# A change to a kernel

A Trainium2 kernel in raw Bass. Each change is traced through the code before it is run; then its result is given, and at the end why.

## The inputs

The reference program's inputs, by name, type and shape:

~~~text
x: float32 [6250, 128]
src: int32 [100000]
dst: int32 [100000]
edge_attr_16: float32 [100000, 16]
edge_type_8: int32 [100000]
edge_weight1: float32 [100000, 1]
L0_gnn_W_l: float32 [128, 128]
L0_gnn_b_l: float32 [128]
L0_gnn_W_r: float32 [128, 128]
L1_gnn_weight: float32 [8, 128, 128]
L1_gnn_bias: float32 [128]
L2_gnn_W: float32 [5, 256, 256]
L2_gnn_w_ih: float32 [768, 256]
L2_gnn_w_hh: float32 [768, 256]
L2_gnn_b_ih: float32 [768]
L2_gnn_b_hh: float32 [768]
L2_gnn_l0_w: float32 [256, 384]
L2_gnn_l0_b: float32 [256]
L2_gnn_l1_w: float32 [128, 256]
L2_gnn_l1_b: float32 [128]
L3_gnn_eW1: float32 [272, 128]
L3_gnn_eb1: float32 [128]
L3_gnn_eW2: float32 [128, 128]
L3_gnn_eb2: float32 [128]
L3_gnn_nW1: float32 [256, 128]
L3_gnn_nb1: float32 [128]
L3_gnn_nW2: float32 [128, 128]
L3_gnn_nb2: float32 [128]
~~~

## The kernel

This version passes the check below. Parts that the changes do not touch are left out, as marked.

~~~python
from contextlib import ExitStack
import concourse.bass as bass
from concourse import mybir
F32 = mybir.dt.float32
I32 = mybir.dt.int32
ALU = mybir.AluOpType
ACT = mybir.ActivationFunctionType
AX = mybir.AxisListType
D = 128
LANES = 125
TILES = 50
NODES = LANES * TILES
PAIRS = TILES // 2
PAIR = 2 * LANES
EDGES = 100000
RELS = 8
ATTR = 16
SLOT = 128
WIDE = TILES * SLOT
COLS = 784
PART = 112
PART_ENDS = [32, *range(PART, 784 + 1, PART)]
PARTS = len(PART_ENDS)
SPARES = SLOT * COLS - EDGES
FULL_LANES, LAST_EDGES = EDGES // COLS, EDGES % COLS
SPLIT = 112
HALF = 4
GROUP = 16
RING = 32
CHUNKS = -(-((EDGES + TILES * (SLOT - 1)) // SLOT) // RING) * RING
TURNS = CHUNKS // RING
AHEAD = 3
PITCH = CHUNKS + HALF
assert (PITCH - CHUNKS) * SLOT >= SPARES
# ... lines 35 to 42 stand in the diff
LATE = 256
LATE_LAYER, LATE_ROUND, LATE_LAST = 44, 34, 32
assert 2 * LATE_LAYER + 4 * LATE_ROUND + LATE_LAST == LATE
STATE = 2 * D
GATES = 3 * STATE
LN_EPS = 1e-5
NORM_EPS = 1e-12
class Steps:
    def __init__(self, eng, sem, start=0):
        self.eng, self.sem, self.done = eng, sem, start
    def __call__(self, ins):
        ins.then_inc(self.sem, 1)
        self.done = self.done + 1
        self.eng.wait_ge(self.sem, self.done)
class Pipeline:
    def __init__(self, count, unroll, before, after):
        self.count, self.unroll, self.before, self.after = count, unroll, before, after
        self.start = -(-(after + 2) // unroll) * unroll
        self.turns = (count - before - self.start) // unroll
    def run(self, eng, step):
        for j in range(-self.before, self.start):
            step(None, j)
        with eng.Fori(0, self.turns) as i:
            for q in range(self.unroll):
                step(i, self.start + q)
        for j in range(self.start + self.turns * self.unroll, self.count + self.after):
            step(None, j)
    def exists(self, i, off):
        return i is not None or 0 <= off < self.count
    def number(self, i, off):
        return off if i is None else i * self.unroll + off
    def wait(self, eng, sem, i, off, per=1):
        if i is not None or off >= 0:
            eng.wait_ge(sem, self.number(i, off) * per + per)
def semaphores(nc, c):
    made = []
    def clear():
        nc.clear_and_free_semaphores(made)
        nc.all_engine_barrier()
    def sem(name):
        made.append(nc.alloc_semaphore(name))
        return made[-1]
# ... lines 85 to 100 left out
def sort_edges(nc, K, T, scattered, src, dst, edge_attr, edge_type, edge_weight):
    with ExitStack() as c:
        def sb(name, shape, dt=F32):
            return c.enter_context(nc.sbuf_tensor(name, shape, dt))
        sem = semaphores(nc, c)
# ... lines 106 to 137 left out
        first, end, last = sb("first", [128, TILES]), sb("end", [128, TILES]), sb("last", [128, TILES])
# ... lines 139 to 157 left out
        hist_done, counted = sem("hist_done"), sem("counted")
# ... lines 159 to 163 left out
        block = c.enter_context(nc.Block())
# ... lines 165 to 167 left out
        @block.sync
        def _(sp):
            def load(t, a, done):
                whole, rest = lanes_of(a)
                sp.dma_start(t[FULL_LANES:L, LAST_EDGES:C],
                             a[0:C - LAST_EDGES].rearrange("(p c) -> p c", p=1)).then_inc(done, 16)
                sp.dma_start(t[0:SPLIT, :], whole[0:SPLIT]).then_inc(done, 16)
                sp.dma_start(t[SPLIT:FULL_LANES, :], whole[SPLIT:FULL_LANES]).then_inc(done, 16)
                sp.dma_start(t[FULL_LANES:L, 0:LAST_EDGES], rest).then_inc(done, 16)
            load(key_i[0], dst, key_in[0])
            load(key_i[1], src, key_in[1])
            load(type_i, edge_type, rest_in)
            load(norm, edge_weight.rearrange("e o -> (e o)"), rest_in)
# ... lines 181 to 214 left out
        @block.gpsimd
        def _(pool):
# ... lines 217 to 222 left out
            pool.memset(K["ident"][:], 0.0).then_inc(made, 1)
# ... lines 224 to 228 left out
            pool.affine_select(out=K["ident"][:], in_=K["ident"][:], compare_op=ALU.not_equal, fill=1.0,
# ... lines 230 to 245 left out
            with pool.Fori(0, SC_TURNS) as i:
                for r in range(SC_RING):
# ... lines 248 to 250 left out
                    pool.indirect_dma_start(
                        out=T["slots1"], out_offset=bass.IndirectOffsetOnAxis(ap=row_stage[:, r:r + 1], axis=0),
                        in_=rec1_stage[:, r, :], in_offset=None).then_inc(scattered[r // SC_HALF], 16)
            pool.wait_ge(filled2, 16 * 8)
            with pool.Fori(0, NOW_TURNS) as i:
                for r in range(SC_RING):
# ... lines 257 to 259 left out
                    pool.indirect_dma_start(
                        out=T["slots2"], out_offset=bass.IndirectOffsetOnAxis(ap=row_stage[:, r:r + 1], axis=0),
# ... lines 262 to 264 left out
        @block.scalar
        def _(act):
            def stage(i, h, turn, second):
                s = slice(h * SC_HALF, h * SC_HALF + SC_HALF)
                cols = bass.ds(i * SC_RING + h * SC_HALF, SC_HALF)
# ... lines 270 to 304 left out
            for q in range(PARTS):
                act.wait_ge(rows_done, q + 1)
                act.sem_inc(passed, 1)
                with act.Fori(TURN_ENDS[q - 1] if q else 1, TURN_ENDS[q]) as i:
# ... lines 309 to 311 left out
            for q in range(PARTS):
# ... lines 313 to 317 left out
                with act.Fori(low, high) as i:
# ... lines 319 to 322 left out
        @block.tensor
# ... lines 324 to 334 left out
        @block.vector
        def _(dve):
            step = Steps(dve, step_s)
            square, wide = [128, TILES, TILES], [128, TILE_COLS, TILES]
            numbers = K["iota_row"][:, 0:TILES]
# ... lines 340 to 347 left out
            step(dve.tensor_copy(K["iota_row"][:], iota_i[:]))
            step(dve.tensor_copy(tile_no[:], tile_no_i[:]))
            step(dve.tensor_scalar(edge_of[:], K["iota_row"][:, 0:TILES + 1], -1.0, 0.5, ALU.mult, ALU.add))
            for k in range(2):
# ... lines 352 to 361 left out
                with dve.Fori(0, loops) as t:
                    step.done = at + t
                    for n in range(FIVE):
                        col = bass.ds(t * FIVE + n, 1)
                        ins = dve.tensor_scalar(unused[:, n, :], bucket[:], K["iota_row"][0:L, col], 0.0,
# ... lines 367 to 387 left out
                def tables_of_tiles():
# ... lines 389 to 391 left out
                    step(dve.tensor_tensor(less[:], size[:, None, 0:TILES].to_broadcast(square),
                                           size[:, 0:TILES, None].to_broadcast(square), ALU.is_lt))
# ... lines 394 to 398 left out
                    number = K["chunk_no"][:, :, None].to_broadcast(wide)
                    step(dve.tensor_tensor(begun[:], first[:, None, :].to_broadcast(wide), number, ALU.is_le))
                    step(dve.tensor_tensor(ended[:], end[:, None, :].to_broadcast(wide), number, ALU.is_le))
                    step(dve.tensor_tensor(begun[:], begun[:], ended[:], ALU.subtract))
                    step(dve.tensor_tensor(begun[:], begun[:], numbers[:, None, :].to_broadcast(wide), ALU.mult))
# ... lines 404 to 406 left out
                    step(dve.tensor_tensor(less[:], order[:, None, :].to_broadcast(square),
                                           numbers[:, :, None].to_broadcast(square), ALU.is_equal))
                    step(dve.tensor_tensor(less[:], less[:], numbers[:, None, :].to_broadcast(square), ALU.mult))
# ... lines 410 to 412 left out
                for q in range(PARTS):
# ... lines 414 to 419 left out
                    with dve.Fori(0, TILES // FIVE) as t:
                        step.done = at + t * 5
                        tiles = bass.ds(t * FIVE, FIVE)
                        step(dve.tensor_tensor(mine, bucket[:, None, cols].to_broadcast(part),
                                               K["iota_row"][0:L, tiles][:, :, None].to_broadcast(part),
                                               ALU.is_equal))
                        for n in range(FIVE):
                            ins = dve.tensor_tensor_scan(at_rank[:, n, :], ones_c[:, 0:wide_q], mine[:, n, :],
                                                         base[:, bass.ds(t * FIVE + n, 1)], ALU.mult, ALU.add)
# ... lines 429 to 445 left out
def held(eng, value, low, high):
    return bass.RuntimeValue.of_register_unchecked(eng.to_reg(value)).with_bounds(min_val=low, max_val=high)
class Turn:
    def __init__(self, eng, rnd, i, rounds=1):
        self.eng, self.i = eng, i
        self.first = i if isinstance(i, int) else None
        total = rounds * (TURNS + 2)
        turn, two, pair = rnd * TURNS + i, rnd * TILES + 2 * i, rnd * PAIRS + i
        if not isinstance(turn, int):
            turn, two, pair = (held(eng, v, 0, k * total) for v, k in ((turn, 1), (two, 2), (pair, 1)))
        self.turn, self.two, self.pair = turn, two, pair
# ... lines 457 to 464 left out
    def half(self, h):
# ... lines 466 to 468 left out
    def column(self, r, n):
        return bass.ds(self.i * RING + r, n)
def turns(eng, rnd, body, rounds=1):
    for i in range(3):
        body(Turn(eng, rnd, i, rounds))
    with eng.Fori(3, TURNS - 1) as i:
        body(Turn(eng, rnd, i, rounds))
    body(Turn(eng, rnd, TURNS - 1, rounds))
    body(Turn(eng, rnd, TURNS, rounds))
def numbers_of(nc, eng, kind, table, at, n, high):
    _, values = nc.values_load_multi_w_load_instructions(
        table[0:1, bass.ds(at, n)], engines=[kind], min_val=0, max_val=high,
        skip_runtime_bounds_check_because="the sort on the chip makes only numbers of the 50 tiles")
    return values
PE, DVE, ACTE, SPE = (mybir.EngineType.PE, mybir.EngineType.DVE, mybir.EngineType.Activation, mybir.EngineType.SP)
def columns_of_places(nc, eng, kind, K, turn, b, table="slot_col1", high=(TILES - 1) * SLOT):
    now, back = turn.has(b), turn.has(b, 1)
    if now and back:
        one, two = numbers_of(nc, eng, kind, K[table], turn.place_in_round(b, 1), 2, high)
        return two, one
    if now:
        return numbers_of(nc, eng, kind, K[table], turn.place_in_round(b), 1, high)[0], None
    if back:
        return None, numbers_of(nc, eng, kind, K[table], turn.place_in_round(b, 1), 1, high)[0]
    return None, None
class GatherSems:
    def __init__(self, make, name):
        def sem(n):
            return make(f"{name}_{n}")
        self.issued = sem("issued")
        self.row_in = [sem(f"row_in{h}") for h in range(RING // HALF)]
        self.onehot = sem("onehot")
        self.summed = sem("summed")
        self.added = sem("added")
def gather_rows(pool, K, S, table, width, word, rnd):
    for c in range(CHUNKS):
        r, half = c % RING, rnd * (CHUNKS // HALF) + c // HALF
        if c % HALF == 0 and half >= RING // HALF:
            pool.wait_ge(S.summed, half - RING // HALF + 1 + CREDIT)
            pool.sem_inc(S.issued, 1)
        pool.indirect_dma_start(
            out=K["rows"][:, r, 0:width], out_offset=None, in_=table,
            in_offset=bass.IndirectOffsetOnAxis(ap=K["rec"][:, c, word:word + 1].bitcast(I32), axis=0))\
            .then_inc(S.row_in[r // HALF], 16)
class Late:
    def __init__(self, K, T, loaded, done):
        self.K, self.T, self.loaded, self.done = K, T, loaded, done
        self.read, self.at = 0, 0
    def load(self, sp, n):
        if self.read > 0:
            sp.wait_ge(self.done, 16 * self.read)
        sp.dma_start(self.K["late_rec"][:, 0:n, :].rearrange("p c w -> p (c w)"),
                     self.T["late"][:, self.read * REC2:(self.read + n) * REC2]).then_inc(self.loaded, 16)
        self.read += n
    def scatter(self, pool, n, nth):
        pool.wait_ge(self.loaded, 16 * nth)
        for c in range(n):
            pool.indirect_dma_start(
                out=self.T["slots2"],
                out_offset=bass.IndirectOffsetOnAxis(ap=self.K["late_row"][:, self.at + c:self.at + c + 1], axis=0),
                in_=self.K["late_rec"][:, c, :], in_offset=None).then_inc(self.done, 16)
        self.at += n
def sum_half(pe, K, S, prod, turn, h, width, by_row, scaled=None):
    pe.wait_ge(S.onehot, turn.half(h + 1))
    if scaled is None:
        pe.wait_ge(S.row_in[h], turn.turn * (16 * HALF) + 16 * HALF)
    else:
        pe.wait_ge(scaled, turn.half(h + 1))
    pe.wait_ge(S.added, turn.chunk((h - 1) * HALF) + CREDIT)
    for k in range(HALF):
        r = h * HALF + k
        p = prod[h % 2 * 2 + k // 2][:, k % 2 * STATE:k % 2 * STATE + STATE]
        oh = K["onehot"][:, h % ONEHOTS, k, :]
# ... lines 542 to 548 left out
def build_onehots(dve, K, S, q, cols):
    dve.tensor_tensor(K["onehot"][:, q], K["iota_row"][:, None, 0:LANES].to_broadcast([128, HALF, LANES]),
                      K["rec"][:, cols, 1:2].to_broadcast([128, HALF, LANES]), ALU.is_equal).then_inc(S.onehot, 1)
# ... lines 552 to 554 left out
def add_half(nc, dve, K, S, prod, turn, h, added_to):
    cols = numbers_of(nc, dve, DVE, K["chunk_col1"], turn.i * RING + h * HALF, HALF, (TILES - 1) * SLOT)
    dve.wait_ge(S.summed, turn.half(h + 1) + CREDIT)
    for k in range(HALF):
        dve.wait_ge(S.added, turn.chunk(h * HALF + k) + CREDIT)
        into, of = added_to(cols[k], prod[h % 2 * 2 + k // 2][:, k % 2 * STATE:k % 2 * STATE + STATE])
        dve.tensor_tensor(into, into, of, ALU.add).then_inc(S.added, 1)
    build_onehots(dve, K, S, (h + AHEAD) % ONEHOTS, turn.column((h + AHEAD) * HALF, HALF))
def phase(nc, name):
    c = ExitStack()
    def sb(n, shape, dt=F32):
        return c.enter_context(nc.sbuf_tensor(f"{name}_{n}", shape, dt))
    make = semaphores(nc, c)
    def sem(n):
        return make(f"{name}_{n}")
    def bank(n):
        return c.enter_context(nc.psum_tensor(f"{name}_{n}", [128, 512], F32))
    return c, sb, sem, bank
def halves_of(area):
    return area[:].rearrange("p (s n) -> p s n", s=2)
# ... lines 575 to 595 left out
def layer0(nc, K, T, late, x, w_l, b_l, w_r, rel_weight):
    c, sb, sem, bank = phase(nc, "l0")
    with c:
# ... lines 599 to 610 left out
        S = GatherSems(sem, "g")
# ... lines 612 to 617 left out
        x1t_ps_ok, x1t_ok, rel_ps_ok, rel_ok, stored = (
            sem(n) for n in ("x1t_ps_ok", "x1t_ok", "rel_ps_ok", "rel_ok", "stored"))
        block = c.enter_context(nc.Block())
# ... lines 621 to 623 left out
        def sums(col, n=FIRST):
            return ahalves[0:LANES, :, bass.ds(col, n)]
        def xrow(col):
            return state[0:LANES, bass.ds(col, D)]
        def x1row(col):
            return state[0:LANES, bass.ds(col + WIDE, D)]
        @block.sync
        def _(sp):
# ... lines 632 to 637 left out
            late.load(sp, LATE_LAYER)
            table = T["rel"].rearrange("(p t r) f -> p t (r f)", p=LANES, r=RELS)
            def body(turn):
                for b in range(2):
                    if turn.has(b, 1):
                        tile = numbers_of(nc, sp, SPE, K["slot_tile1"], turn.place_in_round(b, 1), 1, TILES - 1)[0]
                        sp.wait_ge(rel_ok, turn.place(b, 1) * 2 + 2)
                        sp.dma_start(table[:, bass.ds(tile, 1), :].rearrange("p t f -> p (t f)"), relrow[:])\
                            .then_inc(stored, 16)
            turns(sp, 0, body)
            sp.wait_ge(stored, 16 * TILES)
        @block.gpsimd
# ... lines 650 to 654 left out
        @block.tensor
        def _(pe):
            pe.sem_inc(S.summed, CREDIT)
            pe.wait_ge(ones_set, 2)
            def body(turn):
                for b in range(2):
                    now, back = columns_of_places(nc, pe, PE, K, turn, b)
                    for n in range(4):
                        if n == 1 and back is not None:
                            pe.wait_ge(x1_ok, turn.place(b, 1) + 1)
                            pe.transpose(x1t_ps[:, 0:LANES], x1[:], K["ident"][0:LANES, 0:LANES])\
                                .then_inc(x1t_ps_ok, 1)
                        if n == 1 and now is not None:
# ... lines 668 to 670 left out
                            pe.transpose(both_ps[:, 0, 0:LANES], mean[:, 0:D], K["ident"][0:LANES, 0:LANES])
                            pe.wait_ge(xs_ok, turn.place(b) + 1)
                            pe.transpose(both_ps[:, 1, 0:LANES], xs[:], K["ident"][0:LANES, 0:LANES])\
# ... lines 674 to 690 left out
        @block.scalar
        def _(act):
            def body(turn):
                for b in range(2):
                    now, back = columns_of_places(nc, act, ACTE, K, turn, b)
                    for n in range(4):
# ... lines 697 to 712 left out
                        if n == 2 and back is not None:
                            if turn.has(b, 2):
                                act.wait_ge(stored, turn.place(b, 1) * 16)
# ... lines 716 to 726 left out
        @block.vector
        def _(dve):
            def body(turn):
                for b in range(2):
                    now, back = columns_of_places(nc, dve, DVE, K, turn, b)
                    for n in range(4):
# ... lines 733 to 737 left out
                        if n == 0 and now is not None:
                            dve.wait_ge(S.added, turn.chunk(b * GROUP) + CREDIT)
                            step = Steps(dve, mean_step, turn.place(b) * 2)
                            step(dve.tensor_single_scalar(cnt[:], ahalves[0:LANES, 1, bass.ds(now + (D - FIRST), 1)],
# ... lines 742 to 766 left out
class GatedWeights:
    def __init__(self, sb, sem, bank, K, w_ih, w_hh, b_ih, b_hh, l0_w, l1_w):
        self.K, self.biases = K, (b_ih, b_hh)
# ... lines 770 to 787 left out
    def load(self, nc, sp):
        for (name, w, t), r in zip(self.plan, self.raw):
            sp.dma_start(r, w.rearrange("(q p) k -> p q k", p=128)).then_inc(self.loaded, 16)
        with nc.allow_non_contiguous_dma(reason="a few biases by partition"):
            for b, r in zip(self.biases, self.b_raw):
                sp.dma_start(r[:], b.rearrange("(q p) -> p q", p=128)).then_inc(self.loaded, 16)
    def transpose(self, pe):
        pe.wait_ge(self.loaded, 16 * 6)
        for n, (blocks, _) in enumerate(self.jobs):
            if n >= 2:
                pe.wait_ge(self.tr_used, n - 1)
            for j, block in enumerate(blocks):
                last = pe.transpose(self.tr[n % 2][:, j * 128:(j + 1) * 128], block, self.K["ident"][:])
            last.then_inc(self.tr_ok, 1)
# ... lines 802 to 810 left out
def layer1(nc, K, T, late, bias, w_ih, w_hh, b_ih, b_hh, l0_w, l1_w):
    c, sb, sem, bank = phase(nc, "l1")
    with c:
# ... lines 814 to 819 left out
        S = GatherSems(sem, "g")
# ... lines 821 to 823 left out
        x2_ok, tr_ok, kept, stored = sem("x2_ok"), sem("tr_ok"), sem("kept"), [sem("stored0"), sem("stored1")]
        block = c.enter_context(nc.Block())
        agg, state = K["agg"], K["state"]
        def sums(col):
            return agg[0:LANES, bass.ds(col, D)]
        @block.sync
        def _(sp):
            sp.dma_start(bias_all[:], bias.rearrange("(a f) -> a f", a=1).to_broadcast([LANES, D]))\
# ... lines 832 to 834 left out
            gated.load(nc, sp)
            late.load(sp, LATE_LAYER)
# ... lines 837 to 840 left out
            def body(turn):
                for b in range(2):
                    if turn.has(b):
# ... lines 844 to 846 left out
                        sp.dma_start(x2_rows[:, bass.ds(tile, 1), :].rearrange("p t f -> p (t f)"), x2[:, odd, :])\
                            .then_inc(stored[odd], 16)
                        sp.dma_start(state_rows[:, bass.ds(tile, 1), 0:D].rearrange("p t f -> p (t f)"), x2[:, odd, :])\
                            .then_inc(stored[odd], 16)
            turns(sp, 0, body)
            sp.wait_ge(zeroed, 16 * 5)
            for q in range(2):
                sp.wait_ge(stored[q], 32 * PAIRS)
        @block.gpsimd
# ... lines 856 to 858 left out
        @block.tensor
        def _(pe):
            pe.sem_inc(S.summed, CREDIT)
            def body(turn):
                for b in range(2):
                    for n in range(4):
                        if n == 2 and turn.has(b):
# ... lines 866 to 868 left out
                            pe.transpose(tr[:, 0:LANES], x2[:, (b + 1) % 2, :], K["ident"][0:LANES, 0:LANES])\
# ... lines 870 to 874 left out
        @block.scalar
        def _(act):
# ... lines 877 to 883 left out
            def body(turn):
                for b in range(2):
                    now, _ = columns_of_places(nc, act, ACTE, K, turn, b)
                    for n in range(4):
                        if turn.chunks():
                            scale(turn, 4 * b + n)
                        if n == 1 and now is not None:
                            norm.deviation(act, K, turn.place(b))
                            act.copy(sums(now), K["zeros"][0:LANES, 0:D])
                            act.copy(state[:, bass.ds(now + WIDE, SLOT)], K["zeros"][:, 0:SLOT]).then_inc(cleared, 1)
                        if n == 2 and now is not None:
                            act.wait_ge(tr_ok, turn.place(b) + 1)
                            act.copy(state[:, bass.ds(now, LANES)], tr[:, 0:LANES]).then_inc(kept, 1)
            gated.keep(act)
            turns(act, 0, body)
        @block.vector
        def _(dve):
            def body(turn):
                for b in range(2):
                    now, _ = columns_of_places(nc, dve, DVE, K, turn, b)
                    for n in range(4):
# ... lines 905 to 907 left out
                        if n == 0 and now is not None:
# ... lines 909 to 911 left out
                            step(dve.scalar_tensor_tensor(y[:], y[:], 0.0, state[0:LANES, bass.ds(now + WIDE, D)],
                                                          ALU.max, ALU.add))
                            norm.moments(dve, y[:], turn.place(b))
                        if n == 1 and now is not None:
                            odd = (b + 1) % 2
                            if turn.has(b, 2):
                                dve.wait_ge(stored[odd], (turn.pair + (b - 2)) * 32)
# ... lines 919 to 925 left out
def layer2(nc, K, T, late, w, l0_b, l1_b, e_w1, e_b1, rounds):
    c, sb, sem, bank = phase(nc, "l2")
    with c:
# ... lines 929 to 939 left out
        S = GatherSems(sem, "g")
# ... lines 941 to 945 left out
        rows_ps_ok, row_ok, stored = sem("rows_ps_ok"), sem("row_ok"), [sem("stored0"), sem("stored1")]
# ... lines 947 to 952 left out
        block = c.enter_context(nc.Block())
# ... lines 954 to 962 left out
        def nodes(col):
            return bass.ds(col, LANES)
        @block.sync
        def _(sp):
            with nc.allow_non_contiguous_dma(reason="a few biases by partition"):
                sp.dma_start(b0[:], l0_b.rearrange("(q p) -> p q", p=128)).then_inc(loaded, 16)
            sp.dma_start(b1[:], l1_b.rearrange("(a f) -> a f", a=1).to_broadcast([LANES, D])).then_inc(loaded, 16)
# ... lines 970 to 978 left out
            for rnd in range(LAST):
                into = T["state"][(rnd + 1) % 2].rearrange("(p t) w -> p t w", p=LANES)
                def body(turn):
                    for b in range(2):
                        if turn.has(b):
# ... lines 984 to 986 left out
                            sp.dma_start(into[:, bass.ds(tile, 1), :].rearrange("p t w -> p (t w)"), row[:, odd, :])\
                                .then_inc(stored[odd], 16)
                weight(rnd + 1)
                late.load(sp, LATE_ROUND)
                turns(sp, rnd, body, rounds)
            def last_body(turn):
                for b in range(2):
                    odd = (b + 1) % 2
                    if turn.has(b, -1):
# ... lines 996 to 999 left out
                        sp.dma_start(xs[:, even, :], x2_rows[:, bass.ds(tile, 1), :].rearrange("p t f -> p (t f)"))\
                            .then_inc(xs_in[even], 16)
                    if turn.has(b, 1):
# ... lines 1003 to 1005 left out
                        sp.dma_start(col_rows[:, bass.ds(tile, 1), :].rearrange("p t f -> p (t f)"),
                                     colrow[:, even, :]).then_inc(col_out[even], 16)
            late.load(sp, LATE_LAST)
# ... lines 1009 to 1011 left out
        @block.gpsimd
        def _(pool):
            for rnd in range(rounds):
                table = T["state"][rnd % 2]
                if rnd > 0:
                    for q in range(2):
                        pool.wait_ge(stored[q], rnd * STORED + 16)
                gather_rows(pool, K, S, table, STATE, 0, rnd)
                late.scatter(pool, LATE_ROUND if rnd < LAST else LATE_LAST, 3 + rnd)
        @block.tensor
        def _(pe):
# ... lines 1023 to 1029 left out
            def combine(rnd):
                pe.wait_ge(raw_in, rnd * 16 + 16)
                for s in range(2):
                    for m in range(2):
                        last = pe.transpose(rest[:, (m * 2 + s) * 128:(m * 2 + s + 1) * 128],
                                            raw[:, s, m * 128:(m + 1) * 128], K["ident"][:])
# ... lines 1036 to 1056 left out
            def round_of(rnd):
                combine(rnd)
                def body(turn):
                    for b in range(2):
                        now, _ = columns_of_places(nc, pe, PE, K, turn, b)
                        for n in range(4):
# ... lines 1063 to 1066 left out
                            if n == 3 and now is not None:
                                pe.wait_ge(new_ok, turn.place(b) + 1)
                                for s in range(2):
                                    last = pe.transpose(trs[0:LANES, s * D:(s + 1) * D], new[:, s, 0:LANES],
                                                        K["ident"][:])
# ... lines 1072 to 1074 left out
            with pe.Fori(0, LAST) as rnd:
                round_of(rnd)
            combine(LAST)
            def last_body(turn):
                for b in range(2):
                    now, back = columns_of_places(nc, pe, PE, K, turn, b)
                    odd = (b + 1) % 2
                    for n in range(4):
# ... lines 1083 to 1090 left out
                        if n == 2 and back is not None:
# ... lines 1092 to 1094 left out
                            pe.transpose(x3t_ps[:, 0:LANES], x3[:, 1 - odd, :], K["ident"][0:LANES, 0:LANES])\
# ... lines 1096 to 1106 left out
                        if n == 1 and now is not None:
# ... lines 1108 to 1112 left out
                            pe.transpose(xt_ps[:, 0:LANES], xs[:, odd, :], K["ident"][0:LANES, 0:LANES])\
# ... lines 1114 to 1124 left out
        @block.scalar
        def _(act):
# ... lines 1127 to 1135 left out
            def gate(turn, n, b, col):
# ... lines 1137 to 1142 left out
                if n == 1:
# ... lines 1144 to 1147 left out
                    act.copy(agg[:, :, bass.ds(col, SLOT)], K["zeros"][:].rearrange("p (s n) -> p s n", s=2))\
# ... lines 1149 to 1153 left out
            with act.Fori(0, LAST) as rnd:
                def body(turn):
                    for b in range(2):
                        now, _ = columns_of_places(nc, act, ACTE, K, turn, b)
                        odd = (b + 1) % 2
                        for n in range(4):
                            if now is not None:
                                gate(turn, n, b, now)
                            if n == 3 and now is not None:
                                act.wait_ge(rows_ps_ok, turn.place(b) + 1)
                                act.wait_ge(stored[odd], (turn.pair + (b - 2)) * 16 + 16)
# ... lines 1165 to 1168 left out
            def last_body(turn):
                for b in range(2):
                    now, back = columns_of_places(nc, act, ACTE, K, turn, b)
                    odd = (b + 1) % 2
                    for n in range(4):
                        if n == 0 and back is not None:
                            norm.deviation(act, K, turn.place_in_round(b, 1))
                        if n == 2 and back is not None:
                            act.wait_ge(x3t_ps_ok, turn.place_in_round(b, 1) + 1)
                            act.copy(x3t[:, 0:LANES], x3t_ps[:, 0:LANES])
                            act.copy(K["state"][:, bass.ds(back + WIDE, LANES)], x3t_ps[:, 0:LANES]).then_inc(x3t_ok, 1)
                            act.copy(K["agg"][0:LANES, bass.ds(back + WIDE, D)], x3[:, 1 - odd, :]).then_inc(x3_kept, 1)
# ... lines 1181 to 1187 left out
                        if n == 3 and back is not None:
                            act.wait_ge(proj_ps_ok, turn.place_in_round(b, 1) + 1)
                            act.copy(K["agg"][0:LANES, bass.ds(back, D)], proj_ps[0:LANES, 0, :])
# ... lines 1191 to 1200 left out
        @block.vector
        def _(dve):
# ... lines 1203 to 1229 left out
                        if turn.chunks():
                            add_half(nc, dve, K, S, prod, turn, 4 * b + n, into)
                        if now is not None:
                            gate(turn, n, b, now)
            dve.sem_inc(S.added, CREDIT)
            dve.sem_inc(stored[0], 16)
            dve.sem_inc(stored[1], 16)
            build_first(dve, K, S)
            with dve.Fori(0, LAST) as rnd:
                turns(dve, rnd, body, rounds)
                dve.wait_ge(cleared, rnd * TILES + TILES)
            def last_body(turn):
                for b in range(2):
                    now, _ = columns_of_places(nc, dve, DVE, K, turn, b)
                    odd = (b + 1) % 2
                    for n in range(4):
                        if turn.chunks():
                            add_half(nc, dve, K, S, prod, turn, 4 * b + n, into)
                        if n == 0 and turn.has(b, 1):
                            step = Steps(dve, y_step, turn.place_in_round(b, 1) * 2)
                            dve.wait_ge(y_ps_ok, turn.place_in_round(b, 1) + 1)
                            step(dve.tensor_tensor(y[:], y_ps[0:LANES, :], b1[:], ALU.add))
                            step(dve.scalar_tensor_tensor(y[:], y[:], 0.0, xs[:, 1 - odd, :], ALU.max, ALU.add))
                            norm.moments(dve, y[:], turn.place_in_round(b, 1))
                        if n == 1 and turn.has(b, 1):
                            if turn.has(b, 3):
                                dve.wait_ge(x3_kept, turn.place_in_round(b, 2))
                            norm.scaled(dve, x3[:, 1 - odd, :], y[:], turn.place_in_round(b, 1)).then_inc(x3_ok, 1)
                        if now is not None:
                            gate(turn, n, b, now)
            turns(dve, LAST, last_body, rounds)
def edge_mlp(nc, K, T, late, row_in, e_w1, e_w2, e_b2, n_w1, n_b1, n_w2, n_b2, out):
    c, sb, sem, bank = phase(nc, "l3")
    with c:
        HALVES = CHUNKS // HALF
        W = HALF * D
        LEAD = 2
        NODE_LAG = 4
        K["chunk_col2"] = sb("chunk_col2", [1, CHUNKS], I32)
        w_attr = sb("w_attr", [HALF * REC2, W])
# ... lines 1270 to 1276 stand in the diff
        w1n, w2n, b1n, b2n = sb("w1n", [D, 2, D]), sb("w2n", [D, D]), sb("b1n", [D, 1]), sb("b2n", [LANES, D])
        hidn, y, x4 = sb("hidn", [D, SLOT]), sb("y", [LANES, D]), sb("x4", [LANES, 2, D])
        norm = Norm(sb, sem)
        hidn_ps, yn_ps = bank("hidn_ps"), bank("yn_ps")
# ... lines 1281 to 1287 stand in the diff
        hid_t_ps_ok, hid_t_ok = sem("hid_t_ps_ok"), sem("hid_t_ok")
        msg_ps_ok, pre2_ok, msg_ok = sem("msg_ps_ok"), sem("pre2_ok"), sem("msg_ok")
        sum_ok, added = sem("sum_ok"), sem("added")
        hidn_ps_ok, hidn_ok, yn_ps_ok, y_step = sem("hidn_ps_ok"), sem("hidn_ok"), sem("yn_ps_ok"), sem("y_step")
        x4_ok, stored = sem("x4_ok"), [sem("stored0"), sem("stored1")]
        block = c.enter_context(nc.Block())
        source_rows = K["agg"][0:LANES, 0:WIDE]
        x3_rows, x3t = K["agg"][0:LANES, WIDE:2 * WIDE], K["state"][:, WIDE:2 * WIDE]
        sums = K["state"]
        line = Pipeline(HALVES, DEEP, LEAD, 4 * NODE_LAG - 1)
        number, exists, wait_half, run = line.number, line.exists, line.wait, line.run
        def place(i, off, n, back=0):
            k = off // 4 - NODE_LAG - back
            if off % 4 != n or (i is None and not 0 <= k < TILES):
                return None
            return k if i is None else i * (DEEP // 4) + k
        def node_column(eng, kind, k):
# ... lines 1305 to 1335 stand in the diff
                    .then_inc(loaded, 16)
            sp.dma_start(K["chunk_col2"][:], T["chunk_tile2"][0:CHUNKS].rearrange("(a q) -> a q", a=1))\
                .then_inc(loaded, 16)
            sp.dma_start(w2[:], e_w2).then_inc(loaded, 16)
            sp.dma_start(b2[:], e_b2.rearrange("(a f) -> a f", a=1).to_broadcast([128, D])).then_inc(loaded, 16)
            for k in range(2):
                sp.dma_start(w1n[:, k, :], n_w1[k * D:(k + 1) * D, :]).then_inc(loaded, 16)
# ... lines 1343 to 1354 stand in the diff
        @block.gpsimd
# ... lines 1356 to 1362 stand in the diff
                for k in range(HALF):
                    pool.indirect_dma_start(
                        out=gathered[:, q, k * D:(k + 1) * D], out_offset=None, in_=T["xcol"],
                        in_offset=bass.IndirectOffsetOnAxis(ap=slots[:, half % DEEP, k, 0:1].bitcast(I32), axis=0))\
                        .then_inc(row_in[q], 16)
        @block.tensor
        def _(pe):
            def step(i, off):
                if exists(i, off + 1):
                    q = (off + 1) % DEEP
# ... lines 1373 to 1379 stand in the diff
                if exists(i, off):
                    cols = numbers_of(nc, pe, PE, K["chunk_col2"], number(i, off) * HALF, HALF, (TILES - 1) * SLOT)
                    wait_half(pe, tr_ok, i, off)
                    wait_half(pe, pre1_ok, i, off - 1)
                    pe.matmul(hid_ps[:], slots_t[:, off % 2, :], w_attr[:], start=True, stop=False)
                    for k in range(HALF):
                        last = pe.matmul(hid_ps[:, k * D:(k + 1) * D],
                                         onehot_t[:, off % 2, k * SLOT:(k + 1) * SLOT],
                                         source_rows[:, bass.ds(cols[k], D)],
                                         start=False, stop=(k == HALF - 1))
                    last.then_inc(hid_ps_ok, 1)
                if exists(i, off - 1):
                    wait_half(pe, hid_ok, i, off - 1)
                    wait_half(pe, hid_t_ok, i, off - 2)
                    for k in range(HALF):
                        last = pe.transpose(hid_t_ps[:, k * SLOT:(k + 1) * SLOT],
                                            hid[:, (off - 1) % 2, k * D:(k + 1) * D], K["ident"][:])
                    last.then_inc(hid_t_ps_ok, 1)
                if exists(i, off - 2):
                    wait_half(pe, hid_t_ok, i, off - 2)
                    wait_half(pe, pre2_ok, i, off - 3)
                    for k in range(HALF):
                        last = pe.matmul(msg_ps[:, k * D:(k + 1) * D],
                                         hid_t[:, off % 2, k * SLOT:(k + 1) * SLOT], w2[:], start=True, stop=True)
                    last.then_inc(msg_ps_ok, 1)
                if exists(i, off - 3):
                    wait_half(pe, msg_ok, i, off - 3)
                    if i is not None or off - 4 >= 0:
# ... lines 1408 to 1414 stand in the diff
                if k is not None:
                    col = node_column(pe, PE, k)
                    if i is None:
                        pe.wait_ge(added, min(CHUNKS, (off - 3) * HALF))
                    else:
                        pe.wait_ge(added, number(i, off - 3) * HALF)
                    if i is not None or k > 0:
                        pe.wait_ge(hidn_ok, k)
                    pe.matmul(hidn_ps[:, 0:LANES], w1n[:, 0, :], x3t[:, bass.ds(col, LANES)], start=True, stop=False)
                    pe.matmul(hidn_ps[:, 0:LANES], w1n[:, 1, :], sums[:, bass.ds(col, LANES)], start=False, stop=True)\
                        .then_inc(hidn_ps_ok, 1)
                k = place(i, off, 2)
                if k is not None:
                    pe.wait_ge(hidn_ok, k + 1)
                    if i is not None or k > 0:
                        pe.wait_ge(y_step, k * 2 - 1)
                    pe.matmul(yn_ps[0:LANES, 0:D], hidn[:, 0:LANES], w2n[:], start=True, stop=True)\
                        .then_inc(yn_ps_ok, 1)
            pe.wait_ge(loaded, 192)
            run(pe, step)
        @block.scalar
        def _(act):
            def step(i, off):
                if exists(i, off + 1):
                    b = (off + 1) % 2
                    wait_half(act, tr_ps_ok, i, off + 1)
                    wait_half(act, hid_ps_ok, i, off - 1)
                    act.copy(onehot_t[:, b, :], onehot_ps[0:LANES, :])
                    act.copy(slots_t[:, b, :], slots_ps[0:HALF * REC2, 0:SLOT]).then_inc(tr_ok, 1)
                if exists(i, off - 1):
                    wait_half(act, hid_t_ps_ok, i, off - 1)
                    wait_half(act, msg_ps_ok, i, off - 3)
                    act.copy(hid_t[:, (off - 1) % 2, :], hid_t_ps[:]).then_inc(hid_t_ok, 1)
                if exists(i, off):
                    wait_half(act, pre1_ok, i, off)
                    wait_half(act, hid_t_ps_ok, i, off - 2)
                    act.activation(hid[:, off % 2, :], pre1[:], ACT.Silu).then_inc(hid_ok, 1)
                if exists(i, off - 2):
                    wait_half(act, pre2_ok, i, off - 2)
                    wait_half(act, sum_ok, i, off - 4)
                    act.activation(msg[:, off % 2, :], pre2[:], ACT.Silu).then_inc(msg_ok, 1)
                k = place(i, off, 0, 1)
                if k is not None:
                    norm.deviation(act, K, k)
                k = place(i, off, 1)
                if k is not None:
                    act.wait_ge(hidn_ps_ok, k + 1)
                    if i is not None or k > 0:
                        act.wait_ge(yn_ps_ok, k)
                    act.activation(hidn[:, 0:LANES], hidn_ps[:, 0:LANES], ACT.Silu, bias=b1n[:]).then_inc(hidn_ok, 1)
            run(act, step)
        @block.vector
        def _(dve):
            def step(i, off):
# ... lines 1469 to 1476 stand in the diff
                    wait_half(dve, hid_ps_ok, i, off)
                    turn = off // FETCH if i is None else i * (DEEP // FETCH) + off // FETCH
                    dve.wait_ge(row_in[off % FETCH], turn * (16 * HALF) + 16 * HALF)
                    wait_half(dve, hid_ok, i, off - 1)
                    dve.tensor_tensor(pre1[:], hid_ps[:], gathered[:, off % FETCH, :], ALU.add).then_inc(pre1_ok, 1)
                if exists(i, off - 2):
                    wait_half(dve, msg_ps_ok, i, off - 2)
                    wait_half(dve, msg_ok, i, off - 3)
                    dve.tensor_tensor(pre2[:].rearrange("p (k f) -> p k f", k=HALF),
                                      msg_ps[:].rearrange("p (k f) -> p k f", k=HALF),
                                      b2[:, None, :].to_broadcast([128, HALF, D]), ALU.add).then_inc(pre2_ok, 1)
                if exists(i, off - 3):
                    cols = numbers_of(nc, dve, DVE, K["chunk_col2"], number(i, off - 3) * HALF, HALF,
                                      (TILES - 1) * SLOT)
                    wait_half(dve, sum_ok, i, off - 3)
                    for k in range(HALF):
                        if i is not None or (off - 3) * HALF + k > 0:
                            dve.wait_ge(added, number(i, off - 3) * HALF + k)
                        a = sums[:, bass.ds(cols[k], LANES)]
                        dve.tensor_tensor(a, a, sum_ps[:, k * LANES:(k + 1) * LANES], ALU.add).then_inc(added, 1)
                k = place(i, off, 1, 1)
                if k is not None:
                    buf = (off // 4 - NODE_LAG - 1) % 2
                    if i is not None:
                        dve.wait_ge(stored[buf], i * 16 + (off // 4 - NODE_LAG - 1) // 2 * 16)
                    elif k >= 2:
                        dve.wait_ge(stored[buf], k // 2 * 16)
                    norm.scaled(dve, x4[:, buf, :], y[:], k).then_inc(x4_ok, 1)
                k = place(i, off, 3)
                if k is not None:
                    col = node_column(dve, DVE, k)
                    step = Steps(dve, y_step, k * 2)
                    dve.wait_ge(yn_ps_ok, k + 1)
                    if i is not None or k > 0:
                        dve.wait_ge(x4_ok, k)
                    step(dve.tensor_tensor(y[:], yn_ps[0:LANES, 0:D], b2n[:], ALU.add))
                    step(dve.scalar_tensor_tensor(y[:], x3_rows[:, bass.ds(col, D)], 2.0, y[:], ALU.mult, ALU.add))
                    norm.moments(dve, y[:], k)
            dve.memset(w_attr[:], 0.0).then_inc(zeroed, 1)
            dve.memset(sums[:, 0:WIDE], 0.0).then_inc(zeroed, 1)
            dve.wait_ge(zeroed, 2)
            dve.wait_ge(loaded, 192)
            run(dve, step)
def gnn(nc, x, src, dst, edge_attr_16, edge_type_8, edge_weight1, L0_gnn_W_l, L0_gnn_b_l, L0_gnn_W_r,
        L1_gnn_weight, L1_gnn_bias, L2_gnn_W, L2_gnn_w_ih, L2_gnn_w_hh, L2_gnn_b_ih, L2_gnn_b_hh,
        L2_gnn_l0_w, L2_gnn_l0_b, L2_gnn_l1_w, L2_gnn_l1_b, L3_gnn_eW1, L3_gnn_eb1, L3_gnn_eW2, L3_gnn_eb2,
        L3_gnn_nW1, L3_gnn_nb1, L3_gnn_nW2, L3_gnn_nb2, out):
    with ExitStack() as c:
        K = {}
        def buffers(*specs):
            for name, shape, *dt in specs:
                K[name] = c.enter_context(nc.sbuf_tensor(name, shape, *(dt or [F32])))
        T = tables(nc, c)
        buffers(("ident", [128, 128]), ("iota_row", [128, 128]), ("ones", [128, 128]), ("before", [128, 128]),
                ("chunk_no", [128, TILE_COLS]), ("eps", [128, 1]), ("zeros", [128, 2 * SLOT]),
                ("rec", [128, CHUNKS + AHEAD * HALF, REC1]),
                ("chunk_col1", [1, CHUNKS], I32),
                ("slot_tile1", [1, TILES], I32), ("slot_col1", [1, TILES], I32),
                ("slot_tile2", [1, TILES], I32), ("slot_col2", [1, TILES], I32),
                ("late_rec", [128, max(LATE_LAYER, LATE_ROUND), REC2]), ("late_row", [128, LATE], I32))
        def sems(name, n):
            return [c.enter_context(nc.semaphore(f"{name}{r}")) for r in range(n)]
        sort_edges(nc, K, T, sems("scattered", 2), src, dst, edge_attr_16, edge_type_8, edge_weight1)
        buffers(("agg", [128, 2 * WIDE]), ("state", [128, 2 * WIDE]))
        late = Late(K, T, *sems("late_loaded", 1), *sems("late_scattered", 1))
        with ExitStack() as g:
            def scoped(*specs):
                for name, shape, *dt in specs:
                    K[name] = g.enter_context(nc.sbuf_tensor(name, shape, *(dt or [F32])))
            scoped(("onehot", [128, ONEHOTS, HALF, LANES]), ("rows", [128, RING, STATE]))
# ... lines 1547 to 1552 left out
        edge_mlp(nc, K, T, late, sems("edge_row_in", FETCH), L3_gnn_eW1, L3_gnn_eW2, L3_gnn_eb2,
# ... lines 1554 to 1577 left out
~~~

## The check

Each version is built for the chip and then run in the instruction-level simulator with its race detector on. The run must end, and the outputs must be finite and agree with the reference within bounds. A version can fail by a data race, a semaphore race, a deadlock, NaN or inf, wrong values, a read of memory that it has not written, or a refusal by the build. The simulator fills memory that was never written with NaN and refuses most reads of bytes that still belong to an earlier tile.

## Change 1, to the kernel above

~~~diff
--- before.py
+++ after.py
@@ -35,8 +35,9 @@
 ONEHOTS = 4
 CREDIT = 8
 LAG = 3
-DEEP = 8
-FETCH = DEEP
+DEEP = 16
+FETCH = 8
+LOADED = 8
 TILE_COLS = 8
 REC1 = 4
 REC2 = 2 + ATTR
@@ -1270,7 +1271,7 @@
         w2, b2 = sb("w2", [D, D]), sb("b2", [128, D])
         slots = sb("slots", [128, DEEP, HALF, REC2])
         gathered = sb("gathered", [128, FETCH, W])
-        onehot = sb("onehot", [128, DEEP, HALF, LANES])
+        onehot = sb("onehot", [128, FETCH, HALF, LANES])
         onehot_t, slots_t = sb("onehot_t", [LANES, 2, HALF * SLOT]), sb("slots_t", [HALF * REC2, 2, SLOT])
         pre1, hid, hid_t = sb("pre1", [128, W]), sb("hid", [128, 2, W]), sb("hid_t", [D, 2, HALF * SLOT])
         pre2, msg = sb("pre2", [128, W]), sb("msg", [128, 2, W])
@@ -1281,7 +1282,7 @@
         onehot_ps, slots_ps, hid_ps, hid_t_ps, msg_ps, sum_ps = (
             bank(n) for n in ("onehot_ps", "slots_ps", "hid_ps", "hid_t_ps", "msg_ps", "sum_ps"))
         loaded, zeroed = sem("loaded"), sem("zeroed")
-        slots_in = [sem(f"slots_in{q}") for q in range(DEEP)]
+        slots_in = [sem(f"slots_in{q}") for q in range(DEEP // LOADED)]
         issued, onehot_ok = sem("issued"), sem("onehot_ok")
         tr_ps_ok, tr_ok = sem("tr_ps_ok"), sem("tr_ok")
         hid_ps_ok, pre1_ok, hid_ok = sem("hid_ps_ok"), sem("pre1_ok"), sem("hid_ok")
@@ -1305,31 +1306,27 @@
             return numbers_of(nc, eng, kind, K["slot_col2"], k, 1, (TILES - 1) * SLOT)[0]
         def wait_slots(eng, i, off):
             turn = off // DEEP if i is None else i + off // DEEP
-            eng.wait_ge(slots_in[off % DEEP], turn * 16 + 16)
+            eng.wait_ge(slots_in[off % DEEP // LOADED], turn * 16 + 16)
         @block.sync
         def _(sp):
             table = T["slots2"].rearrange("(p q) w -> p q w", p=128)
             out_rows = out.rearrange("(p t) f -> p t f", p=LANES)
             STORE_LAG = NODE_LAG + 3
-            def load(i, off):
-                wait_half(sp, pre1_ok, i, off - DEEP)
-                sp.dma_start(slots[:, off % DEEP], table[:, bass.ds(number(i, off) * HALF, HALF), :])\
-                    .then_inc(slots_in[off % DEEP], 16)
+            def load(block):
+                area = block % (DEEP // LOADED)
+                if block >= DEEP // LOADED:
+                    sp.wait_ge(pre1_ok, block * LOADED - DEEP + LOADED)
+                sp.dma_start(slots[:, area * LOADED:(area + 1) * LOADED],
+                             table[:, block * LOADED * HALF:(block + 1) * LOADED * HALF, :]
+                             .rearrange("p (h k) w -> p h k w", k=HALF)).then_inc(slots_in[area], 16)
             def store(k, buf):
                 tile = numbers_of(nc, sp, SPE, K["slot_tile2"], k, 1, TILES - 1)[0]
                 sp.wait_ge(x4_ok, k + 1)
                 sp.dma_start(out_rows[:, bass.ds(tile, 1), :].rearrange("p t f -> p (t f)"), x4[:, buf, :])\
                     .then_inc(stored[buf], 16)
-            def turn(i, off):
-                for q in range(DEEP):
-                    load(i, off + q)
-                    if q % 4 == 2:
-                        k = (off + q) // 4 - STORE_LAG
-                        if i is not None or k >= 0:
-                            store(k if i is None else i * (DEEP // 4) + k, k % 2)
             sp.wait_ge(late.done, 16 * LATE)
-            for j in range(DEEP):
-                load(None, j)
+            for block in range(DEEP // LOADED):
+                load(block)
             sp.wait_ge(zeroed, 1)
             for k in range(HALF):
                 sp.dma_start(w_attr[k * REC2 + 2:(k + 1) * REC2, k * D:(k + 1) * D], e_w1[2 * D:2 * D + ATTR, :])\
@@ -1343,12 +1340,12 @@
             sp.dma_start(w2n[:], n_w2).then_inc(loaded, 16)
             sp.dma_start(b1n[:], n_b1.rearrange("(p a) -> p a", a=1)).then_inc(loaded, 16)
             sp.dma_start(b2n[:], n_b2.rearrange("(a f) -> a f", a=1).to_broadcast([LANES, D])).then_inc(loaded, 16)
-            turn(None, DEEP)
-            turn(None, 2 * DEEP)
-            turn(None, 3 * DEEP)
-            with sp.Fori(4, HALVES // DEEP) as i:
-                turn(i, 0)
-            for k in range((HALVES // 4) - STORE_LAG, TILES):
+            for block in range(DEEP // LOADED, HALVES // LOADED):
+                load(block)
+                for k in range(block * LOADED // 4 - STORE_LAG, (block + 1) * LOADED // 4 - STORE_LAG):
+                    if k >= 0:
+                        store(k, k % 2)
+            for k in range(HALVES // 4 - STORE_LAG, TILES):
                 store(k, k % 2)
             for q in range(2):
                 sp.wait_ge(stored[q], 16 * PAIRS)
@@ -1356,7 +1353,8 @@
         def _(pool):
             for half in range(HALVES):
                 q = half % FETCH
-                pool.wait_ge(slots_in[half % DEEP], half // DEEP * 16 + 16)
+                if half % LOADED == 0:
+                    pool.wait_ge(slots_in[half % DEEP // LOADED], half // DEEP * 16 + 16)
                 if half >= FETCH:
                     pool.wait_ge(pre1_ok, half - FETCH + 1)
                 pool.sem_inc(issued, 1)
@@ -1373,7 +1371,7 @@
                     wait_half(pe, onehot_ok, i, off + 1)
                     wait_half(pe, tr_ok, i, off)
                     for k in range(HALF):
-                        pe.transpose(onehot_ps[0:LANES, k * SLOT:(k + 1) * SLOT], onehot[:, q, k, :], K["ident"][:])
+                        pe.transpose(onehot_ps[0:LANES, k * SLOT:(k + 1) * SLOT], onehot[:, q % FETCH, k, :], K["ident"][:])
                     pe.transpose(slots_ps[0:HALF * REC2, 0:SLOT], slots[:, q].rearrange("p k w -> p (k w)"),
                                  K["ident"][:])\
                         .then_inc(tr_ps_ok, 1)
@@ -1408,7 +1406,7 @@
                         pe.wait_ge(added, number(i, off - 3) * HALF)
                     for k in range(HALF):
                         last = pe.matmul(sum_ps[:, k * LANES:(k + 1) * LANES],
-                                         msg[:, (off - 3) % 2, k * D:(k + 1) * D], onehot[:, (off - 3) % DEEP, k, :],
+                                         msg[:, (off - 3) % 2, k * D:(k + 1) * D], onehot[:, (off - 3) % FETCH, k, :],
                                          start=True, stop=True)
                     last.then_inc(sum_ok, 1)
                 k = place(i, off, 0)
@@ -1469,8 +1467,8 @@
                 if exists(i, off + 2):
                     q = (off + 2) % DEEP
                     wait_slots(dve, i, off + 2)
-                    wait_half(dve, sum_ok, i, off + 2 - DEEP)
-                    dve.tensor_tensor(onehot[:, q], K["iota_row"][:, None, 0:LANES].to_broadcast([128, HALF, LANES]),
+                    wait_half(dve, sum_ok, i, off + 2 - FETCH)
+                    dve.tensor_tensor(onehot[:, q % FETCH], K["iota_row"][:, None, 0:LANES].to_broadcast([128, HALF, LANES]),
                                       slots[:, q, :, 1:2].to_broadcast([128, HALF, LANES]), ALU.is_equal)\
                         .then_inc(onehot_ok, 1)
                 if exists(i, off):
~~~

### Trace

1. The hunks, in order.
 - `DEEP` goes 8→16, `FETCH` is fixed at 8, `LOADED = 8` is new.
 - `slots` doubles to 16 halves by its shape. `onehot` is sized by `FETCH` and keeps 8.
 - `slots_in` becomes `DEEP // LOADED` = 2 semaphores.
 - `wait_slots` picks `slots_in[off % DEEP // LOADED]`.
 - SP's `load` becomes a block load of 8 halves. `turn` goes.
 - SP's dynamic loop becomes a Python loop over blocks, with two stores per block.
 - Pool waits for `slots_in` once per 8 halves.
 - PE's transpose and its sum matmul index `onehot` modulo `FETCH`.
 - DVE builds `onehot` modulo `FETCH` and waits `sum_ok` at `off + 2 - FETCH`.
 - Indirectly, `DEEP` also feeds `Pipeline`, `place`, the `row_in` turn and every expression in `i`.

2. Counts. 106350 edge slots make 831 chunks, rounded to `CHUNKS` = 832, so `HALVES` = 208. `Pipeline(208, 16, 2, 15)` gives `start` = ceil(17/16)·16 = 32 and `turns` = (208-2-32)//16 = 10. The head is -2..31, the loop covers 32..191 and the tail 192..222. In the loop the largest prefetch is half 191+2 = 193, below 208. Every half is met once.

3. Does the new block load name the right bytes? `slots[:, area*8:(area+1)*8]` is [128, 8, 4, 18]. The source is 32 chunks of `table`, rearranged to `p h k w` with k=4: the same shape. Blocks 0 and 1 load before the weights, then 2..25, so 26·8 = 208 halves. Half 23: area 23%16//8 = 0, turn 1, value 32, which block 2's load (second on area 0) gives. In the loop, i=1, off=40: number 56, area 1, turn 1+2 = 3, value 64; block 7 is the fourth on area 1. Consistent.

4. Can block 2 overwrite halves 0..7 while they are read? It waits `pre1_ok` ≥ 2·8-16+8 = 8. Half 7's `pre1` follows `hid_ps_ok`, which follows `tr_ok`, hence the transposes of `slots`. It also waits the full `row_in` count, so the gathers that read the offsets are complete; DVE's own comparison reached half 9 and `onehot_ok` was consumed by PE for half 7. Block 3 waits 16, and covers 8..15 alike. Closed by `sp.wait_ge(pre1_ok, block * LOADED - DEEP + LOADED)`. Two loads on one `slots_in` are also separated this way, since half 7's consumers had waited for the first.

5. Pool skips seven of eight waits. At half 8 it waits `slots_in[1]` ≥ 16, at half 16 `slots_in[0]` ≥ 32. One DMA brings all eight halves, and the full multiple of 16 is the landing condition in the Trainium skill's DMA page. This closes.

6. `onehot` with 8 areas. Half 10 goes to area 2, where half 2 lay, and DVE waits `sum_ok` for half 2. PE transposed half 2 before it summed it. PE's transpose uses `q % FETCH`, its matmul `(off - 3) % FETCH`; loop bases are multiples of 16, so i does not disturb the remainder. `gathered` uses `i * (DEEP // FETCH) + off // FETCH` = 2i + off//8: i=1, off=32 gives 6, and number 48//8 = 6. Correct.

7. Can SP's new order deadlock? Block b stores k = 2b-7 and 2b-6. The larger needs `x4` at step 4(2b-6+5)+1 = 8b-3, whose `onehot` prefetch is half 8b-1, in block b-1: already loaded. Load b+1 needs `pre1_ok` ≥ 8b; step 8b-1 prefetches half 8b+1, in block b, loaded. The last block, 25, stores 43 and 44; the final range is 45..49. No cycle, and each tile is stored once.

8. Space. `slots` grows by 8·4·18·4 = 2304 bytes a partition. The large buffers are `agg` and `state` at 51200 each, `rec` 13504, `gathered` 16384 and `onehot` 16000. With the smaller visible ones the sum is near 196000 bytes, against about 208 KiB usable. No close limit appears.

9. `place` in the loop. `i * (DEEP // 4) + k` is now 4i + k. At i=0, off=32..47 gives k=4..7 with back 0 and 3..6 with back 1. At i=1, back 1 gives 7..10. In the tail `i` is None and k continues at 44 (43 with back 1). The numbers for `norm`, `x4_ok` and `hidn_ok` use k itself, so they follow.

10. Which expressions use `i` without `place`? The `x4` reuse wait on DVE does: `dve.wait_ge(stored[buf], i * 16 + (off // 4 - NODE_LAG - 1) // 2 * 16)`. Does it still ask for k//2 stores? With `DEEP` = 8, k = 2i + kk and k//2·16 = 16i + kk//2·16, which matches. Now k = 4i + kk, so the right value is 32i + kk//2·16. The line still adds 16i.
 - i=0: kk=3..6 ask 16, 32, 32, 48. Correct.
 - i=1, off=33: kk=3, k=7, buf 1. Needed 48 (stores 1, 3, 5); asked 16+16 = 32 (stores 1, 3).
 - i=9, off=33: k=39. Needed 304; asked 160.
 - Tail: `k // 2 * 16`, correct again.

11. Does anything else order store 5 before `norm.scaled(dve, x4[:, buf, :], y[:], k)` for k=7? The store is an SP DMA reading `x4[:, 1, :]`, and its own completion raises `stored[1]`. The wait for 32 was already met when tile 5 was written (k=5, i=0 asked 32). SP's loads raise `slots_in`, which DVE waits on, but at i=1, off=33 the newest load it has waited for is block 6's (half 51), which SP issues before store 5. The Trainium skill's DMA page says completion is not FIFO per issuing engine and that the completion semaphore is the ordering available. SP waits on `stored` only at its end. The DMA's read of `x4` buffer 1 and DVE's overwrite are therefore unordered.

12. A later consequence: at k=9 the wait is 48 where 64 is needed. DVE has by then waited on `stored[1]` for neither store 5's nor store 7's count, so increments from either can help meet it. This semaphore weakness comes after the unordered overwrite at k=7.

13. Ranking. Loads, `onehot`, gathers and store order hold. The missed factor in the `stored` wait leaves the `x4` overwrite unordered from tile 7 on, on every schedule as far as waits go, even if the DMA usually finishes in time. The forecast is a data race on `x4`, ahead of the semaphore race at tile 9.

Verdict before the run: it fails with a data race (chance of passing: 4 in 100).

### Result

The version failed with a data race.

~~~text
RaceCondition: Single-core race (core 0)
WRITE(l3_x4) without proper synchronization with prior op READ(l3_x4) that updates l3_stored1 to 48, but this WRITE only waited on l3_stored1 >= 32 since its last clear or decrement (180 increments before that are not counted). The prior op is SDMA packets on HWDGE queue of SP (qSPDynamicHW) engines 0,1,2,3,4 (#549 on engine 0).
Prior Instruction I-37836 :  SP DMACopy out=[dt.float32@out_0_dram_set:R[SP_tmp_37834][[6400, 125], [1, 128]], R64[SP_bcreg1_lo:SP_bcreg1_hi]] in=[dt.float32@l3_x4_set+128:[[256, 125], [1, 128]], R64[SP_bcreg1_lo:SP_bcreg1_hi]] queue=qSPDynamicHW mode=Copy oob_is_err=True cce_op=AluOpType.bypass single_packet=False ant_dge_precooked=True  update:S[l3_stored1]+=16
Current Instruction I-47832 : DVE TensorScalarPtr wait:S[l3_scale_step]>=R[DVE_tmp_47827] out=[dt.float32@l3_x4_set+128:[[256, 125], [1, 128]]] in=[dt.float32@l3_y_set:[[128, 125], [1, 128]], dt.float32@l3_mean_var_set:[[2, 125], [1, 1]], dt.float32@l3_rstd_set:[[1, 125], [1, 1]]] op0=AluOpType.subtract reverse0=False op1=AluOpType.mult reverse1=False apply_transpose=False is_tensor_scalar_addr=False is_scalar_tensor_tensor=False is_tensor_tensor_scan=False negate_second_output=False  update:S[l3_x4_ok]++1
~~~

## Trying a fix

Step 10 found this. DVE's write of `l3_x4` at offset 128 is tile 7 in buffer 1, with a wait for 32; SP's store of tile 5 raises `l3_stored1` to 48. The factor `i * 16` must follow `DEEP`: 32 per loop turn.

~~~diff
--- before.py
+++ after.py
@@ -1497,5 +1497,5 @@
                     buf = (off // 4 - NODE_LAG - 1) % 2
                     if i is not None:
-                        dve.wait_ge(stored[buf], i * 16 + (off // 4 - NODE_LAG - 1) // 2 * 16)
+                        dve.wait_ge(stored[buf], i * (DEEP // 8 * 16) + (off // 4 - NODE_LAG - 1) // 2 * 16)
                     elif k >= 2:
                         dve.wait_ge(stored[buf], k // 2 * 16)
~~~

A turn now holds four tiles, two per buffer, so the wait asks for every earlier store on that buffer: 48 at tile 7, 64 at tile 9, 304 at tile 39. The stricter wait could block: tile 2b-4 at step 8b+5 needs the second store of block b, whose own load asks only for `pre1_ok` of 8b-8 and whose `x4` comes from step 8b-3. No cycle appears. A fault hidden in a left-out line remains the main risk. Chance of passing: 92 in 100.

The patched version passed the check.

The run confirms that the wait for 32i is right and blocks nothing; the patched version was not run on a chip. The patch cures the fault: it asks for exactly the earlier stores on that buffer, and gives up no part of the change. The other printed terms in `i`, in `wait_slots` and in the `row_in` turn, already follow `DEEP`.

## Why change 1 failed

The reuse of an `x4` buffer is ordered only by the completion of its earlier stores. The Trainium skill's DMA page gives the rule: completion is not FIFO per issuing engine, and the completion semaphore is the ordering available. Before the change a trip held two tiles, one store per buffer, so 16i was exact. A chip is exposed too: a late store could send tile 7's values to tile 5's output rows.

The trace in hindsight. The forecast was right, and steps 10 and 11 decided it. Recounted, 160 against 304 at k=39 also holds, as do the loop bounds 32..191, the store pairs 2b-7 and 2b-6, and the 2304-byte growth. One intermediate number in step 2 is false: `CHUNKS` floors 106350 by 128 to 830, not 831. Rounding up to a multiple of 32 gives 832 either way, so nothing after it changes. Step 13's "from tile 7 on" is too wide: the loop's last tile at this wait is 42, and from tile 43 the tail asks for the full count, as step 10 says. The failing run does not test step 12's shared increments at k=9; the patched version asks 32+32 = 64 there, so that weakness is gone. Its pass also supports steps 3 to 9 on block loads, `onehot` areas and store order. The deciding wait is printed. The body of `Norm`, on which steps 9 and 11 lean, is left out; the message shows its `x4` write carrying only a wait on `l3_scale_step`.

To carry over. When a loop's unroll constant changes, recompute every wait that multiplies the loop variable by a literal, at the second trip: the first trip, i=0, hides a wrong factor.
